# A change to a kernel

A Trainium2 kernel in Tile for eight cores. Each change is traced through the code before it is run; then its result is given, and at the end why.

## The inputs

From the reference program:

~~~python
kernel_name = 'mk_adj_preln_d1_adj_r2_12b02e'
~~~

The reference program's inputs, by name, type and shape, before any split over the cores:

~~~text
x: bfloat16 [8, 1024, 256]
adj: bfloat16 [8, 1024, 1024]
L0_gnn_W1: bfloat16 [512, 256]
L0_gnn_b1: bfloat16 [512]
L0_gnn_gamma: bfloat16 [512]
L0_gnn_beta: bfloat16 [512]
L0_gnn_W2: bfloat16 [256, 512]
L0_gnn_b2: bfloat16 [256]
~~~

## The kernel

This version passes the check below.

~~~python
from concourse import bass, mybir
import concourse.tile as tile
from concourse.masks import make_identity
from concourse.libnrt import get_dma_mask_from_physical, logical_to_physical_core_id, PhysicalAddress
F32 = mybir.dt.float32
BF16 = mybir.dt.bfloat16
I32 = mybir.dt.int32
ACT = mybir.ActivationFunctionType
OP = mybir.AluOpType
ENG = mybir.EngineType
MESH = ("core_a", "core_b", "hbm")
P = 128
KB = 8
D = 256
HID = 512
EPS = 1e-5
TINY = 1.1754944e-38
def input_shard_spec():
    return {"x": (MESH, None, None), "adj": (MESH, None, None)}
def kernel(tc, ins, outs):
    nc = tc.nc
    x, adj = ins["x"], ins["adj"]
    W1, b1 = ins["L0_gnn_W1"], ins["L0_gnn_b1"]
    gamma, beta = ins["L0_gnn_gamma"], ins["L0_gnn_beta"]
    W2, b2 = ins["L0_gnn_W2"], ins["L0_gnn_b2"]
    out = outs[0]
    out_v = out.rearrange("r (k p) d -> p r k d", p=P)
    pe, dve, act, pool = nc.tensor, nc.vector, nc.scalar, nc.gpsimd
    with (
        tc.sbuf_pool(name="sb", bufs=1) as sb,
        tc.sbuf_pool(name="wk", bufs=3) as wk,
        tc.psum_pool(name="ps", bufs=1) as ps,
    ):
        every = [sb.tile([P, 8, D], BF16, name=f"every{k}") for k in range(KB)]
        y = [sb.tile([P, D], BF16, name=f"y{k}") for k in range(KB)]
        x_sb = sb.tile([P, KB, D], BF16, name="x_sb")
        adj_sb = [sb.tile([P, KB, D], BF16, name=f"adj{q}") for q in range(4)]
        x_v = x[0].rearrange("(k p) d -> p k d", p=P)
        adj_v = adj[0].rearrange("(k p) e -> p k e", p=P)
        b1_sb = sb.tile([4, P], BF16, name="b1_sb")
        gamma_b = sb.tile([P, HID], BF16, name="gamma_b")
        w2_sb = sb.tile([P, 2, HID], BF16, name="w2_sb")
        wrow = sb.tile([P, 1024], BF16, name="wrow")
        beta_b = sb.tile([P, HID], BF16, name="beta_b")
        b2_b = sb.tile([P, D], BF16, name="b2_b")
        ident = sb.tile([P, P], BF16, name="ident")
        ones = sb.tile([P, 1], BF16, name="ones")
        epsc = sb.tile([P, 1], F32, name="epsc")
        junkw = sb.tile([P, 512], BF16, name="junkw")
        h_sb = sb.tile([P, KB, D + 8], BF16, name="h_sb")
        mv = sb.tile([P, KB, 2], F32, name="mv")
        rs = sb.tile([P, KB], F32, name="rs")
        nmr = sb.tile([P, KB], F32, name="nmr")
        H = sb.tile([P, KB, 1024], BF16, name="H")
        HT = sb.tile([P, KB, 1024], BF16, name="HT")
        deg = sb.tile([P, KB], F32, name="deg")
        Be = sb.tile([P, KB], F32, name="Be")
        m1 = sb.tile([P, KB, D], BF16, name="m1")
        Ds = sb.tile([P, KB], F32, name="Ds")
        Dr = sb.tile([P, KB], F32, name="Dr")
        Dn = sb.tile([P, KB], F32, name="Dn")
        Dnh = sb.tile([P, KB], BF16, name="Dnh")
        Dnb = sb.tile([P, 1024], F32, name="Dnb")
        vec = sb.tile([P, 4], F32, name="vec")
        w1t = sb.tile([P, 2, HID], BF16, name="w1t")
        w2g = sb.tile([P, 2, HID], BF16, name="w2g")
        w2n = sb.tile([P, 2, HID], BF16, name="w2n")
        wsum = sb.tile([P, 2], F32, name="wsum")
        wmean = sb.tile([P, 2], F32, name="wmean")
        w2c = sb.tile([P, 4, D], BF16, name="w2c")
        vcol = sb.tile([P, 2], F32, name="vcol")
        vch = sb.tile([P, 2], BF16, name="vch")
        v_b = sb.tile([P, D], F32, name="v_b")
        base = sb.tile([P, KB, D], F32, name="base")
        xb = sb.tile([P, KB, D], F32, name="xb")
        tT = sb.tile([P, 2, 1024], BF16, name="tT")
        rT = sb.tile([P, 4, 1024], BF16, name="rT")
        r2T = sb.tile([P, 4, 1024], BF16, name="r2T")
        xw2 = sb.tile([P, KB, D], BF16, name="xw2")
        mean = sb.tile([P, KB], F32, name="mean")
        var = sb.tile([P, KB], F32, name="var")
        rstd = sb.tile([P, KB], F32, name="rstd")
        m2 = sb.tile([P, KB, D], BF16, name="m2")
        Hb = lambda k, e: H[:, k, e * P : (e + 1) * P]
        b1c = lambda hb: vec[:, hb : hb + 1]
        def acc(shape, name, dt=F32):
            return ps.tile(shape, dt, name=name, tag="acc", bufs=6)
        def side(shape, name, dt=F32):
            return ps.tile(shape, dt, name=name, tag="side", bufs=2)
        def load(eng, t, src):
            eng.dma_start(out=t, in_=src)
        def bn(k):
            st = wk.tile([P, 6], F32, name="bst")
            dve.bn_stats(st[:], x_sb[:, k, :])
            return st
        def aggr(k, st):
            dve.bn_aggr(mv[:, k, :], st[:])
        def ln_root(g):
            ks = slice(g * 2, g * 2 + 2)
            act.activation(rs[:, ks], mv[:, ks, 1], ACT.Sqrt, bias=epsc[:])
        def ln_coef(g):
            ks = slice(g * 2, g * 2 + 2)
            dve.reciprocal(rs[:, ks], rs[:, ks])
            dve.scalar_tensor_tensor(nmr[:, ks], mv[:, ks, 0], -1.0, rs[:, ks], OP.mult, OP.mult)
        def norm_act(k):
            act.activation(h_sb[:, k, 0:D], x_sb[:, k, :], ACT.Relu, bias=nmr[:, k : k + 1], scale=rs[:, k : k + 1])
        def norm_dve(k):
            dve.tensor_scalar(h_sb[:, k, 0:D], x_sb[:, k, :], rs[:, k : k + 1], nmr[:, k : k + 1], OP.mult, OP.add)
            dve.tensor_scalar(h_sb[:, k, 0:D], h_sb[:, k, 0:D], 0.0, None, OP.max)
        def compare(q):
            dve.tensor_scalar(H[:, :, q * D : (q + 1) * D], adj_sb[q][:], 0.0, None, OP.not_equal)
        def transpose_load(g):
            c, e = g // 2 * 512, g % 2 * 4
            nc.sync.dma_start_transpose(out=HT[:, e : e + 4, c : c + 512], in_=adj[0, c : c + 512, e * P : (e + 4) * P])
        def transpose_compare(g):
            c, e = g // 2 * 512, g % 2 * 4
            dve.tensor_scalar(HT[:, e : e + 4, c : c + 512], HT[:, e : e + 4, c : c + 512], 0.0, None, OP.not_equal)
        sps = {}
        def s_mm(e, lo, hi):
            if lo == 0:
                sps[e] = acc([P, D + 1], "sp")
            for k in range(lo, hi):
                pe.matmul(sps[e][:], lhsT=Hb(k, e), rhs=h_sb[:, k, 0 : D + 1], start=k == 0, stop=k == KB - 1)
        def s_out(e):
            dve.tensor_scalar(deg[:, e : e + 1], sps[e][:, D : D + 1], 1.0, None, OP.max)
            dve.reciprocal(Be[:, e : e + 1], deg[:, e : e + 1])
            act.activation(m1[:, e, :], sps[e][:, 0:D], ACT.Copy, scale=Be[:, e : e + 1])
        def d_row(k):
            junk = wk.tile([P, 1024], BF16, name="djunk")
            dve.scalar_tensor_tensor(junk[:], H[:, k, :], 1.0, wrow[:], OP.mult, OP.mult, accum_out=Ds[:, k : k + 1])
        tps = {}
        def t_mm(ch, db, lo, hi):
            if lo == 0:
                tps[ch, db] = acc([P, 512], "tps")
            for e in range(lo, hi):
                pe.matmul(tps[ch, db][:], lhsT=m1[:, e, db * P : (db + 1) * P], rhs=HT[:, e, ch * 512 : (ch + 1) * 512], start=e == 0, stop=e == KB - 1)
        def t_out(ch, db):
            cs = slice(ch * 512, (ch + 1) * 512)
            dve.tensor_tensor(tT[:, db, cs], tps[ch, db][:], Dnb[:, cs], OP.mult)
        def dn_row(g):
            dps = side([P, 512], "dps")
            for j in range(4):
                k = g * 4 + j
                pe.matmul(dps[:, j * P : (j + 1) * P], lhsT=Dnh[:, k : k + 1].to_broadcast([P, P]), rhs=ident[:], start=j == 0, stop=j == 3)
            act.copy(Dnb[:, g * 512 : (g + 1) * 512], dps[:])
        def r_group(ch, hb):
            cs = slice(ch * 512, (ch + 1) * 512)
            rps = acc([P, 512], "rps")
            for db in range(2):
                pe.matmul(rps[:], lhsT=w1t[:, db, hb * P : (hb + 1) * P], rhs=tT[:, db, cs], start=db == 0, stop=db == 1)
            act.activation(rT[:, hb, cs], rps[:], ACT.Relu, bias=b1c(hb))
            dve.tensor_tensor(r2T[:, hb, cs], rT[:, hb, cs], rT[:, hb, cs], OP.mult)
        def stats(ch):
            ks = slice(ch * 4, ch * 4 + 4)
            stat = side([P, 2, 4], "stat")
            for q, src in ((0, rT), (1, r2T)):
                for j in range(4):
                    k = ch * 4 + j
                    for hb in range(4):
                        pe.matmul(stat[:, q, j : j + 1], lhsT=src[:, hb, k * P : (k + 1) * P], rhs=ones[:], start=q == 0 and j == 0 and hb == 0, stop=q == 1 and j == 3 and hb == 3)
            dve.tensor_scalar(mean[:, ks], stat[:, 0, :], 1.0 / HID, None, OP.mult)
            dve.tensor_tensor(var[:, ks], mean[:, ks], mean[:, ks], OP.mult)
            dve.scalar_tensor_tensor(var[:, ks], stat[:, 1, :], 1.0 / HID, var[:, ks], OP.mult, OP.subtract)
            dve.tensor_scalar(var[:, ks], var[:, ks], 0.0, None, OP.max)
            act.activation(rstd[:, ks], var[:, ks], ACT.Sqrt, bias=epsc[:])
            dve.reciprocal(rstd[:, ks], rstd[:, ks])
        def xw2_mm(k):
            xps = acc([P, D], "xps")
            for hb in range(4):
                pe.matmul(xps[:], lhsT=rT[:, hb, k * P : (k + 1) * P], rhs=w2c[:, hb, :], start=hb == 0, stop=hb == 3)
            return xps
        def xw2_out(k, xps):
            if k % 2 == 0:
                act.activation(xw2[:, k, :], xps[:], ACT.Copy, scale=rstd[:, k : k + 1])
            else:
                dve.tensor_scalar(xw2[:, k, :], xps[:], rstd[:, k : k + 1], None, OP.mult)
        mps = {}
        def m_mm(e, lo, hi):
            if lo == 0:
                mps[e] = (side if e == 1 else acc)([P, D], "mps")
            for k in range(lo, hi):
                pe.matmul(mps[e][:], lhsT=Hb(k, e), rhs=xw2[:, k, :], start=k == 0, stop=k == KB - 1)
        def m_out(e):
            dve.scalar_tensor_tensor(m2[:, e, :], mps[e][:], Be[:, e : e + 1], v_b[:], OP.mult, OP.add)
        with tc.manual_schedule(engines={ENG.SP, ENG.PE, ENG.DVE, ENG.Activation, ENG.Pool}):
            row = lambda v, n: v.rearrange("(o d) -> o d", o=1).to_broadcast([P, n])
            load(nc.sync, x_sb[:, 0:2, :], x_v[:, 0:2, :])
            load(nc.sync, x_sb[:, 2:4, :], x_v[:, 2:4, :])
            load(nc.sync, adj_sb[0][:], adj_v[:, :, 0:D])
            load(nc.sync, x_sb[:, 4:8, :], x_v[:, 4:8, :])
            load(nc.sync, adj_sb[1][:], adj_v[:, :, D : 2 * D])
            load(nc.sync, wrow[:], adj[0, 0:1, :].to_broadcast([P, 1024]))
            for q in range(2, 4):
                load(nc.sync, adj_sb[q][:], adj_v[:, :, q * D : (q + 1) * D])
            for g in range(4):
                transpose_load(g)
            load(nc.sync, w2_sb[:], W2.rearrange("(a p) d -> p a d", p=P))
            load(nc.sync, gamma_b[:], row(gamma, HID))
            load(nc.sync, b1_sb[:], b1.rearrange("(a p) -> a p", p=P))
            nc.sync.dma_start_transpose(out=w1t[:], in_=W1[:, :])
            load(nc.sync, beta_b[:], row(beta, HID))
            load(nc.sync, b2_b[:], row(b2, D))
            dve.memset(junkw[:], 0.0)
            dve.memset(epsc[:], EPS)
            act.activation(rstd[:, 0:1], epsc[:], ACT.Sqrt, bias=epsc[:])
            make_identity(nc, ident[:])
            pool.memset(h_sb[:, :, D : D + 1], 1.0)
            pool.memset(ones[:], 1.0)
            wps = acc([P, 512], "wps")
            for i in range(11):
                pe.matmul(wps[:], lhsT=junkw[:, 0:P], rhs=junkw[:], start=True, stop=True)
            st = {}
            st[0], st[1] = bn(0), bn(1)
            aggr(0, st[0])
            aggr(1, st[1])
            ln_root(0)
            st[2], st[3] = bn(2), bn(3)
            ln_coef(0)
            norm_act(0)
            aggr(2, st[2])
            aggr(3, st[3])
            ln_root(1)
            norm_act(1)
            compare(0)
            ln_coef(1)
            norm_act(2)
            norm_act(3)
            st[4], st[5] = bn(4), bn(5)
            aggr(4, st[4])
            aggr(5, st[5])
            ln_root(2)
            st[6], st[7] = bn(6), bn(7)
            ln_coef(2)
            norm_act(4)
            aggr(6, st[6])
            aggr(7, st[7])
            ln_root(3)
            norm_act(5)
            compare(1)
            ln_coef(3)
            norm_dve(6)
            norm_dve(7)
            for e in range(4):
                s_mm(e, 0, 4)
            for e in range(4):
                s_mm(e, 4, KB)
            compare(2)
            s_out(0)
            s_out(1)
            compare(3)
            s_out(2)
            s_out(3)
            for e in range(4, KB):
                s_mm(e, 0, KB)
                d_row(e - 4)
                s_out(e)
                if e == 4:
                    transpose_compare(0)
                if e == 6:
                    transpose_compare(1)
            dprod = []
            for k in range(5, KB):
                t = sb.tile([P, 1024], BF16, name=f"dprod{k}")
                pool.tensor_tensor(t[:], H[:, k, :], wrow[:], OP.mult)
                dprod.append(t)
            for k in range(4, 5):
                d_row(k)
            for k in range(5, KB):
                t = dprod[k - 5]
                act.activation(t[:], t[:], ACT.Copy, accum_out=Ds[:, k : k + 1])
            t_mm(0, 0, 0, 7)
            t_mm(0, 1, 0, 7)
            t_mm(0, 0, 7, 8)
            t_mm(0, 1, 7, 8)
            transpose_compare(2)
            transpose_compare(3)
            vps = acc([P, 4], "vps", BF16)
            pe.transpose(vps[:], b1_sb[:], ident[0:4, 0:4])
            act.copy(vec[:], vps[:])
            dve.tensor_scalar(Dr[:], Ds[:], TINY, None, OP.max)
            dve.reciprocal(Dr[:], Dr[:])
            dve.scalar_tensor_tensor(Dn[:], Ds[:], 0.0, Dr[:], OP.is_gt, OP.mult)
            dve.tensor_copy(Dnh[:], Dn[:])
            for a in range(2):
                dve.scalar_tensor_tensor(w2g[:, a, :], w2_sb[:, a, :], 1.0, gamma_b[:], OP.mult, OP.mult, accum_out=wsum[:, a : a + 1])
            dve.tensor_scalar(wmean[:], wsum[:], 1.0 / HID, None, OP.mult)
            for a in range(2):
                dve.tensor_scalar(w2n[:, a, :], w2g[:, a, :], wmean[:, a : a + 1], None, OP.subtract)
                nc.sync.dma_start_transpose(out=w2c[:, :, a * P : (a + 1) * P], in_=w2n[:, a, :])
            t_mm(1, 0, 0, KB)
            dn_row(0)
            dn_row(1)
            t_out(0, 0)
            t_out(0, 1)
            t_mm(1, 1, 0, KB)
            t_out(1, 0)
            t_out(1, 1)
            for a in range(2):
                t = sb.tile([P, HID], F32, name=f"vprod{a}")
                pool.tensor_tensor(t[:], w2_sb[:, a, :], beta_b[:], OP.mult)
                act.activation(t[:], t[:], ACT.Copy, accum_out=vcol[:, a : a + 1])
            act.copy(vch[:], vcol[:])
            pool.tensor_tensor(xb[:], x_sb[:], b2_b[:].unsqueeze(1).to_broadcast([P, KB, D]), OP.add)
            pool.tensor_tensor(base[:], xb[:], h_sb[:, :, 0:D], OP.add)
            for hb in range(4):
                r_group(0, hb)
            r_group(1, 0)
            r_group(1, 1)
            stats(0)
            r_group(1, 2)
            r_group(1, 3)
            for k in range(4):
                xw2_out(k, xw2_mm(k))
            stats(1)
            for k in range(4, 8):
                xw2_out(k, xw2_mm(k))
            m_mm(0, 0, 4)
            vps2 = side([P, D], "vps2")
            for a in range(2):
                pe.matmul(vps2[:, a * P : (a + 1) * P], lhsT=vch[:, a : a + 1].to_broadcast([P, P]), rhs=ident[:], start=a == 0, stop=a == 1)
            act.copy(v_b[:], vps2[:])
            m_mm(1, 0, 4)
            m_mm(2, 0, 4)
            for e in range(3):
                m_mm(e, 4, 8)
                m_out(e)
            for e in range(3, KB):
                m_mm(e, 0, KB)
                m_out(e)
            for k in range(KB):
                yps = acc([P, D], "yps")
                for e in range(KB):
                    pe.matmul(yps[:], lhsT=HT[:, e, k * P : (k + 1) * P], rhs=m2[:, e, :], start=e == 0, stop=e == KB - 1)
                dve.scalar_tensor_tensor(y[k][:], yps[:], Dn[:, k : k + 1], base[:, k, :], OP.mult, OP.add)
        with tc.collective(replica_groups=[list(range(8))], shared_outs=[t[:] for t in every], sems=KB) as cc:
            for arm in tc.SwitchCoreId([ENG.Pool, ENG.SP], n=256):
                rank = arm.logical % 8
                src = int(arm) % 128
                dst = logical_to_physical_core_id(arm.logical - rank, arm.node_id_4, trn_type="TRN2")
                if rank == 0:
                    cc.wait_entry_barrier(synchronizes=[t[:] for t in every])
                    inc = 0
                    for r in range(1, 8):
                        other = logical_to_physical_core_id(arm.logical + r, arm.node_id_4, trn_type="TRN2")
                        inc += get_dma_mask_from_physical(other, dst).bit_count()
                    for k in range(2):
                        nc.sync.dma_start(out=out_v[:, 0, k, :], in_=y[k][:])
                    for k in range(KB):
                        if k >= 2:
                            nc.sync.dma_start(out=out_v[:, 0, k, :], in_=y[k][:])
                        cc.wait_inc(cc.sems[k], inc, acquire=[every[k][:]])
                        nc.sync.dma_start(out=out_v[:, 1:8, k, :], in_=every[k][:, 1:8, :])
                else:
                    pa = PhysicalAddress.from_phys(dst, node_id=arm.node_id_4)
                    mask = get_dma_mask_from_physical(src, dst)
                    for k in range(KB):
                        cc.remote_dma(
                            every[k][:, rank, :], y[k][:], remote_sem=cc.sems[k],
                            pid=pa.pnc, routing_id=pa.rid, dma_engine_mask=mask,
                        )
~~~

## The check

Each version is built for the chip and then run in the instruction-level simulator with its race detector on. The run must end, and the outputs must be finite and agree with the reference within bounds. A version can fail by a data race, a semaphore race, a deadlock, NaN or inf, wrong values, a read of memory that it has not written, or a refusal by the build. The simulator fills memory that was never written with NaN and refuses most reads of bytes that still belong to an earlier tile. Tile gives a tile its slot at its first write; tiles of one tag take their slots in the order in which the code first writes them, while other ready work may be reordered; a deadlock over slots is found when the kernel is built.

## Change 1, to the kernel above

~~~diff
--- before.py
+++ after.py
@@ -45,7 +45,6 @@
         b2_b = sb.tile([P, D], BF16, name="b2_b")
         ident = sb.tile([P, P], BF16, name="ident")
         ones = sb.tile([P, 1], BF16, name="ones")
-        epsc = sb.tile([P, 1], F32, name="epsc")
         junkw = sb.tile([P, 512], BF16, name="junkw")
         h_sb = sb.tile([P, KB, D + 8], BF16, name="h_sb")
         mv = sb.tile([P, KB, 2], F32, name="mv")
@@ -61,12 +60,17 @@
         Dn = sb.tile([P, KB], F32, name="Dn")
         Dnh = sb.tile([P, KB], BF16, name="Dnh")
         Dnb = sb.tile([P, 1024], F32, name="Dnb")
+        Dc = sb.tile([P, 2, KB], F32, name="Dc")
+        rows = sb.tile([1, 3, HID], BF16, name="rows")
+        orow = sb.tile([1, P], BF16, name="orow")
+        half = sb.tile([P, KB], F32, name="half")
+        dprod = sb.tile([P, KB, 1024], BF16, name="dprod")
+        nwmean = sb.tile([P, 2], F32, name="nwmean")
         vec = sb.tile([P, 4], F32, name="vec")
         w1t = sb.tile([P, 2, HID], BF16, name="w1t")
         w2g = sb.tile([P, 2, HID], BF16, name="w2g")
         w2n = sb.tile([P, 2, HID], BF16, name="w2n")
         wsum = sb.tile([P, 2], F32, name="wsum")
-        wmean = sb.tile([P, 2], F32, name="wmean")
         w2c = sb.tile([P, 4, D], BF16, name="w2c")
         vcol = sb.tile([P, 2], F32, name="vcol")
         vch = sb.tile([P, 2], BF16, name="vch")
@@ -95,13 +99,11 @@
             return st
         def aggr(k, st):
             dve.bn_aggr(mv[:, k, :], st[:])
-        def ln_root(g):
-            ks = slice(g * 2, g * 2 + 2)
-            act.activation(rs[:, ks], mv[:, ks, 1], ACT.Sqrt, bias=epsc[:])
-        def ln_coef(g):
-            ks = slice(g * 2, g * 2 + 2)
-            dve.reciprocal(rs[:, ks], rs[:, ks])
-            dve.scalar_tensor_tensor(nmr[:, ks], mv[:, ks, 0], -1.0, rs[:, ks], OP.mult, OP.mult)
+        def ln_rstd(lo, hi):
+            pool.tensor_scalar(rs[:, lo:hi], mv[:, lo:hi, 1], EPS, None, OP.add)
+            pool.tensor_tensor(rs[:, lo:hi], rs[:, lo:hi], half[:, lo:hi], OP.pow)
+        def ln_bias(lo, hi):
+            pool.scalar_tensor_tensor(nmr[:, lo:hi], mv[:, lo:hi, 0], -1.0, rs[:, lo:hi], OP.mult, OP.mult)
         def norm_act(k):
             act.activation(h_sb[:, k, 0:D], x_sb[:, k, :], ACT.Relu, bias=nmr[:, k : k + 1], scale=rs[:, k : k + 1])
         def norm_dve(k):
@@ -126,8 +128,11 @@
             dve.reciprocal(Be[:, e : e + 1], deg[:, e : e + 1])
             act.activation(m1[:, e, :], sps[e][:, 0:D], ACT.Copy, scale=Be[:, e : e + 1])
         def d_row(k):
-            junk = wk.tile([P, 1024], BF16, name="djunk")
-            dve.scalar_tensor_tensor(junk[:], H[:, k, :], 1.0, wrow[:], OP.mult, OP.mult, accum_out=Ds[:, k : k + 1])
+            dve.scalar_tensor_tensor(dprod[:, k, :], H[:, k, :], 1.0, wrow[:], OP.mult, OP.mult, accum_out=Dc[:, 0, k : k + 1])
+        def d_prod(eng, k, lo=0, hi=1024):
+            eng.tensor_tensor(dprod[:, k, lo:hi], H[:, k, lo:hi], wrow[:, lo:hi], OP.mult)
+        def d_sum(k, lo=0, hi=1024):
+            act.activation(dprod[:, k, lo:hi], dprod[:, k, lo:hi], ACT.Copy, accum_out=Dc[:, lo // 512, k : k + 1])
         tps = {}
         def t_mm(ch, db, lo, hi):
             if lo == 0:
@@ -137,12 +142,12 @@
         def t_out(ch, db):
             cs = slice(ch * 512, (ch + 1) * 512)
             dve.tensor_tensor(tT[:, db, cs], tps[ch, db][:], Dnb[:, cs], OP.mult)
-        def dn_row(g):
+        def dn_row(ch):
             dps = side([P, 512], "dps")
             for j in range(4):
-                k = g * 4 + j
+                k = ch * 4 + j
                 pe.matmul(dps[:, j * P : (j + 1) * P], lhsT=Dnh[:, k : k + 1].to_broadcast([P, P]), rhs=ident[:], start=j == 0, stop=j == 3)
-            act.copy(Dnb[:, g * 512 : (g + 1) * 512], dps[:])
+            act.copy(Dnb[:, ch * 512 : (ch + 1) * 512], dps[:])
         def r_group(ch, hb):
             cs = slice(ch * 512, (ch + 1) * 512)
             rps = acc([P, 512], "rps")
@@ -161,9 +166,8 @@
             dve.tensor_scalar(mean[:, ks], stat[:, 0, :], 1.0 / HID, None, OP.mult)
             dve.tensor_tensor(var[:, ks], mean[:, ks], mean[:, ks], OP.mult)
             dve.scalar_tensor_tensor(var[:, ks], stat[:, 1, :], 1.0 / HID, var[:, ks], OP.mult, OP.subtract)
-            dve.tensor_scalar(var[:, ks], var[:, ks], 0.0, None, OP.max)
-            act.activation(rstd[:, ks], var[:, ks], ACT.Sqrt, bias=epsc[:])
-            dve.reciprocal(rstd[:, ks], rstd[:, ks])
+            dve.tensor_scalar(var[:, ks], var[:, ks], 0.0, EPS, OP.max, OP.add)
+            pool.tensor_tensor(rstd[:, ks], var[:, ks], half[:, ks], OP.pow)
         def xw2_mm(k):
             xps = acc([P, D], "xps")
             for hb in range(4):
@@ -183,123 +187,154 @@
         def m_out(e):
             dve.scalar_tensor_tensor(m2[:, e, :], mps[e][:], Be[:, e : e + 1], v_b[:], OP.mult, OP.add)
         with tc.manual_schedule(engines={ENG.SP, ENG.PE, ENG.DVE, ENG.Activation, ENG.Pool}):
-            row = lambda v, n: v.rearrange("(o d) -> o d", o=1).to_broadcast([P, n])
+            row = lambda v: v.rearrange("(o d) -> o d", o=1)
             load(nc.sync, x_sb[:, 0:2, :], x_v[:, 0:2, :])
             load(nc.sync, x_sb[:, 2:4, :], x_v[:, 2:4, :])
             load(nc.sync, adj_sb[0][:], adj_v[:, :, 0:D])
             load(nc.sync, x_sb[:, 4:8, :], x_v[:, 4:8, :])
-            load(nc.sync, adj_sb[1][:], adj_v[:, :, D : 2 * D])
-            load(nc.sync, wrow[:], adj[0, 0:1, :].to_broadcast([P, 1024]))
-            for q in range(2, 4):
+            for q in range(1, 4):
                 load(nc.sync, adj_sb[q][:], adj_v[:, :, q * D : (q + 1) * D])
-            for g in range(4):
-                transpose_load(g)
+            transpose_load(0)
+            transpose_load(1)
             load(nc.sync, w2_sb[:], W2.rearrange("(a p) d -> p a d", p=P))
-            load(nc.sync, gamma_b[:], row(gamma, HID))
-            load(nc.sync, b1_sb[:], b1.rearrange("(a p) -> a p", p=P))
+            transpose_load(2)
+            transpose_load(3)
             nc.sync.dma_start_transpose(out=w1t[:], in_=W1[:, :])
-            load(nc.sync, beta_b[:], row(beta, HID))
-            load(nc.sync, b2_b[:], row(b2, D))
+            load(nc.sync, beta_b[:], row(beta).to_broadcast([P, HID]))
+            load(nc.sync, b2_b[:], row(b2).to_broadcast([P, D]))
+            load(nc.scalar, rows[:, 0:2, :].rearrange("o a d -> o (a d)"), adj[0, 0:1, :])
+            load(nc.scalar, rows[:, 2, :], row(gamma))
+            load(nc.scalar, b1_sb[:], b1.rearrange("(a p) -> a p", p=P))
             dve.memset(junkw[:], 0.0)
-            dve.memset(epsc[:], EPS)
-            act.activation(rstd[:, 0:1], epsc[:], ACT.Sqrt, bias=epsc[:])
+            dve.memset(orow[:], 1.0)
             make_identity(nc, ident[:])
             pool.memset(h_sb[:, :, D : D + 1], 1.0)
             pool.memset(ones[:], 1.0)
-            wps = acc([P, 512], "wps")
-            for i in range(11):
-                pe.matmul(wps[:], lhsT=junkw[:, 0:P], rhs=junkw[:], start=True, stop=True)
+            pool.memset(half[:], -0.5)
+            pool.memset(Dc[:], 0.0)
+            def warm(n):
+                wps = side([P, 512], "wps")
+                for i in range(n):
+                    pe.matmul(wps[:], lhsT=junkw[:, 0:P], rhs=junkw[:], start=True, stop=True)
+            warm(6)
+            for i, (src, dst, cp) in enumerate((
+                (rows[:, 0, :], wrow[:, 0:512], act.copy),
+                (rows[:, 1, :], wrow[:, 512:1024], act.copy),
+            )):
+                bps = side([P, 512], "bps")
+                n = dst.shape[1]
+                pe.matmul(bps[:, 0:n], lhsT=orow[:], rhs=src, start=True, stop=True)
+                cp(dst, bps[:, 0:n])
+            gps = acc([P, 512], "gps")
+            pe.matmul(gps[:], lhsT=orow[:], rhs=rows[:, 2, :], start=True, stop=True)
+            vps = side([P, 4], "vps", BF16)
+            pe.transpose(vps[:], b1_sb[:], ident[0:4, 0:4])
+            dve.tensor_copy(vec[:], vps[:])
+            warm(4)
             st = {}
             st[0], st[1] = bn(0), bn(1)
             aggr(0, st[0])
             aggr(1, st[1])
-            ln_root(0)
+            ln_rstd(0, 2)
+            ln_bias(0, 2)
+            norm_act(0)
+            norm_act(1)
             st[2], st[3] = bn(2), bn(3)
-            ln_coef(0)
-            norm_act(0)
             aggr(2, st[2])
             aggr(3, st[3])
-            ln_root(1)
-            norm_act(1)
             compare(0)
-            ln_coef(1)
+            ln_rstd(2, 4)
+            st[4] = bn(4)
+            ln_bias(2, 4)
             norm_act(2)
             norm_act(3)
-            st[4], st[5] = bn(4), bn(5)
+            st[5] = bn(5)
             aggr(4, st[4])
             aggr(5, st[5])
-            ln_root(2)
-            st[6], st[7] = bn(6), bn(7)
-            ln_coef(2)
+            st[6] = bn(6)
+            ln_rstd(4, 6)
+            st[7] = bn(7)
+            ln_bias(4, 6)
             norm_act(4)
+            norm_act(5)
             aggr(6, st[6])
             aggr(7, st[7])
-            ln_root(3)
-            norm_act(5)
             compare(1)
-            ln_coef(3)
-            norm_dve(6)
+            ln_rstd(6, 8)
+            ln_bias(6, 8)
+            norm_act(6)
             norm_dve(7)
-            for e in range(4):
-                s_mm(e, 0, 4)
+            act.copy(gamma_b[:], gps[:])
+            for k in range(4):
+                s_mm(0, k, k + 1)
+                s_mm(1, k, k + 1)
+            s_mm(2, 0, 4)
+            s_mm(3, 0, 4)
             for e in range(4):
                 s_mm(e, 4, KB)
+            for k in range(5, KB):
+                d_prod(pool, k, 0, 512)
             compare(2)
             s_out(0)
             s_out(1)
             compare(3)
             s_out(2)
             s_out(3)
+            for k in range(5, KB):
+                d_prod(pool, k, 512, 1024)
+            d_prod(pool, 4)
             for e in range(4, KB):
                 s_mm(e, 0, KB)
-                d_row(e - 4)
-                s_out(e)
-                if e == 4:
-                    transpose_compare(0)
-                if e == 6:
-                    transpose_compare(1)
-            dprod = []
+            d_prod(dve, 2)
+            transpose_compare(0)
+            s_out(4)
+            d_sum(2)
+            d_prod(dve, 3)
+            s_out(5)
+            d_sum(3)
             for k in range(5, KB):
-                t = sb.tile([P, 1024], BF16, name=f"dprod{k}")
-                pool.tensor_tensor(t[:], H[:, k, :], wrow[:], OP.mult)
-                dprod.append(t)
-            for k in range(4, 5):
-                d_row(k)
+                d_sum(k, 0, 512)
+            s_out(6)
+            s_out(7)
+            transpose_compare(1)
+            d_row(0)
+            d_row(1)
             for k in range(5, KB):
-                t = dprod[k - 5]
-                act.activation(t[:], t[:], ACT.Copy, accum_out=Ds[:, k : k + 1])
-            t_mm(0, 0, 0, 7)
-            t_mm(0, 1, 0, 7)
-            t_mm(0, 0, 7, 8)
-            t_mm(0, 1, 7, 8)
+                d_sum(k, 512, 1024)
+            d_sum(4)
             transpose_compare(2)
-            transpose_compare(3)
-            vps = acc([P, 4], "vps", BF16)
-            pe.transpose(vps[:], b1_sb[:], ident[0:4, 0:4])
-            act.copy(vec[:], vps[:])
+            dve.tensor_tensor(Ds[:], Dc[:, 0, :], Dc[:, 1, :], OP.add)
             dve.tensor_scalar(Dr[:], Ds[:], TINY, None, OP.max)
             dve.reciprocal(Dr[:], Dr[:])
             dve.scalar_tensor_tensor(Dn[:], Ds[:], 0.0, Dr[:], OP.is_gt, OP.mult)
             dve.tensor_copy(Dnh[:], Dn[:])
-            for a in range(2):
-                dve.scalar_tensor_tensor(w2g[:, a, :], w2_sb[:, a, :], 1.0, gamma_b[:], OP.mult, OP.mult, accum_out=wsum[:, a : a + 1])
-            dve.tensor_scalar(wmean[:], wsum[:], 1.0 / HID, None, OP.mult)
-            for a in range(2):
-                dve.tensor_scalar(w2n[:, a, :], w2g[:, a, :], wmean[:, a : a + 1], None, OP.subtract)
-                nc.sync.dma_start_transpose(out=w2c[:, :, a * P : (a + 1) * P], in_=w2n[:, a, :])
-            t_mm(1, 0, 0, KB)
+            transpose_compare(3)
+            t_mm(0, 0, 0, 4)
+            t_mm(0, 1, 0, 4)
+            t_mm(0, 0, 4, 8)
+            t_mm(0, 1, 4, 8)
+            t_mm(1, 0, 0, 4)
+            t_mm(1, 1, 0, 4)
             dn_row(0)
-            dn_row(1)
             t_out(0, 0)
             t_out(0, 1)
-            t_mm(1, 1, 0, KB)
+            dn_row(1)
+            t_mm(1, 0, 4, 8)
+            t_mm(1, 1, 4, 8)
             t_out(1, 0)
             t_out(1, 1)
             for a in range(2):
+                pool.tensor_tensor(w2g[:, a, :], w2_sb[:, a, :], gamma_b[:], OP.mult)
+                act.activation(w2n[:, a, :], w2g[:, a, :], ACT.Copy, accum_out=wsum[:, a : a + 1])
+            act.mul(nwmean[:], wsum[:], -1.0 / HID)
+            for a in range(2):
+                act.activation(w2n[:, a, :], w2g[:, a, :], ACT.Identity, bias=nwmean[:, a : a + 1])
+                nc.sync.dma_start_transpose(out=w2c[:, :, a * P : (a + 1) * P], in_=w2n[:, a, :])
+            vprod = []
+            for a in range(2):
                 t = sb.tile([P, HID], F32, name=f"vprod{a}")
                 pool.tensor_tensor(t[:], w2_sb[:, a, :], beta_b[:], OP.mult)
-                act.activation(t[:], t[:], ACT.Copy, accum_out=vcol[:, a : a + 1])
-            act.copy(vch[:], vcol[:])
+                vprod.append(t)
             pool.tensor_tensor(xb[:], x_sb[:], b2_b[:].unsqueeze(1).to_broadcast([P, KB, D]), OP.add)
             pool.tensor_tensor(base[:], xb[:], h_sb[:, :, 0:D], OP.add)
             for hb in range(4):
@@ -309,6 +344,9 @@
             stats(0)
             r_group(1, 2)
             r_group(1, 3)
+            for a in range(2):
+                act.activation(vprod[a][:], vprod[a][:], ACT.Copy, accum_out=vcol[:, a : a + 1])
+            act.copy(vch[:], vcol[:])
             for k in range(4):
                 xw2_out(k, xw2_mm(k))
             stats(1)
~~~

### Trace

1. Hunks in order.
 - `epsc` and `wmean` are dropped. `Dc`, `rows`, `orow`, `half`, `dprod` and `nwmean` are added in SBUF.
 - `ln_root`/`ln_coef` become `ln_rstd`/`ln_bias` on Pool, over `rs`, `nmr`, `mv`, `half`.
 - `d_row` writes `dprod` and `Dc[:, 0, k]`; `d_prod` and `d_sum` are new.
 - `dn_row` only renames its argument.
 - `stats` folds EPS into `var` and raises to a power on Pool.
 - The loads are reordered, and three move to the ACT queue. `wrow` and `gamma_b` now come from one-row matmuls (tags "side" and "acc").
 - The main sequence is reordered. `w2g`/`w2n` move to Pool and ACT, and the `vcol` sums move later.

2. Removed names: does any use of `epsc` or `wmean` survive? The readers of `epsc` were `ln_root`, the Sqrt in `stats`, the memset and the first Sqrt, all deleted. `wmean` gives way to `act.mul(nwmean[:], wsum[:], -1.0 / HID)`. The old list `dprod = []` is gone too, so `dprod` inside the helpers means the new tile. The lambda `row` takes one argument, and its callers `row(beta)`, `row(b2)` and `row(gamma)` each give one. No name is left dangling.

3. Who writes each new buffer first? `half` gets `pool.memset(half[:], -0.5)` and `Dc` gets `pool.memset(Dc[:], 0.0)`, both before any `ln_rstd`. `orow` gets the DVE memset before the matmuls that use it. `rows` slots 0 and 1 come from the 1024 values of `adj[0, 0:1, :]`, and slot 2 from gamma. The view `"o a d -> o (a d)"` of [1, 2, 512] is [1, 1024], matching the source. `wrow` receives columns 0:512 and 512:1024 from two copies, so it is complete.

4. The broadcast matmuls: `lhsT=orow[:]` is [1,128] and `src` is [1,512], giving [128,512] fp32. That is 2048 bytes, exactly one bank. The Trainium skill's page on PSUM limits one matmul output to one bank, and this fills it without crossing. Multiplying by 1.0 leaves bf16 values exact, so `wrow` and `gamma_b` equal the old broadcasts.

5. Side slots, two of them, in first-write order: wps, bps, bps, vps, wps, then dps, dps, stat, stat, vps2, mps. The second bps takes the first wps slot, which needs only its six matmuls finished. vps takes the first bps slot after ACT's `cp`. The second wps takes the second bps slot after the other copy. ACT meets these copies before any norm, behind only DMA issues. Can `dve.tensor_copy(vec[:], vps[:])` block DVE for ever? It needs the transpose, which needs `b1_sb` (ACT DMA) and `ident`, neither waiting on later DVE work. The cycle is absent.

6. Acc slots, six: gps takes one, sp0 to sp3 take four, sp4 the sixth. sp5 then needs a release. `act.copy(gamma_b[:], gps[:])` follows `norm_act(6)` on ACT, which needs only DVE and Pool statistics. sp6 and sp7 need sp0 and sp1, released by `s_out(0)` and `s_out(1)`. DVE reaches those after `compare(2)`, before any work needing sp4 or later. The four tps groups need the slots of sp2 to sp5; DVE and ACT issue `s_out(2)` to `s_out(5)` without waiting on t_mm. Then rps tiles use sp6 and sp7, and after `t_out` the tps slots return. At `r_group(0, 0)` all four t_out calls precede in DVE order. No slot waits on itself.

7. Does interleaving `s_mm(0, k, k + 1)` with `s_mm(1, k, k + 1)` disturb accumulation? `lo == 0` allocates once at k=0; start is true only at k=0, and stop at k=7 in the later `s_mm(e, 4, KB)`. The two tiles lie in different banks, and the PSUM page confines a first matmul's clearing to its own bank. The sums survive. The same holds for t_mm in halves 0 to 4 and 4 to 8.

8. Degree sums by column. Rows 0 and 1: `d_row` writes `Dc[:, 0, k]`. Rows 2 and 3: DVE product, then `d_sum(k)` with lo=0 writes index 0. Row 4: Pool product and index 0. Rows 5 to 7: halves, with `lo // 512` equal to 0 then 1. Index 1 for rows 0 to 4 stays zero from the memset. So `Ds = Dc[:,0] + Dc[:,1]` is the full sum in every column. In `dprod` the products are 0/1 times a bf16 value, so the rounding loses nothing.

9. Cross-engine order around this block. Pool's first halves need H columns 0:512, from `compare(0)` and `compare(1)`; the second halves need `compare(2)` and `compare(3)`. ACT: m1 of 4, sum 2, m1 of 5, sum 3, three half sums, m1 of 6 and 7, the other halves, sum 4. DVE: product 2, transpose_compare(0), s_out(4), product 3, s_out(5) to s_out(7), then the rest, and lastly the `Ds` add. Each ACT wait points to DVE or Pool work that does not wait on later ACT work. DVE's `Ds` add waits on ACT's sum 4, whose product Pool makes from compares that DVE has already issued.

10. Is the new normalisation the same function? `rs = (var + EPS)` then `pow` with -0.5 is 1/sqrt(var+EPS). `nmr = -mean * rs` as before. In `stats`, `OP.max` with 0.0 then `OP.add` with EPS keeps the base positive, so no NaN arises. Values read by `norm_act` come from Pool through tracked tiles. The GPSIMD page warns that consecutive Pool instructions do not synchronise the cores; here each partition reads only its own, and tile dependencies cover the rest.

11. Legality on Pool: operands of `rs`, `mv`, `nmr`, `var`, `rstd` and `half` are all SBUF, none PSUM. Whether Pool takes `scalar_tensor_tensor` and `OP.pow` is a matter on which the Trainium skill does not say. This remains a residual build risk, with no printed line against it.

12. The weight path: Pool writes `w2g` in bf16, ACT copies it to `w2n` with fp32 `wsum`, then `Identity` with bias `nwmean` = -mean rewrites `w2n`. This equals subtraction of the mean, now the mean of the rounded products, a tiny difference. The transpose DMA reads `w2n` after the rewrite. All transposes stay on the sync queue, so the two-stream corruption in the DMA page does not arise; the ACT loads are plain.

13. bst slots, three: st4, st5, then aggr(4) and aggr(5) before st6; never more than three live. At the tail Pool does w2g, vprod, xb, base, then `rstd`. None of those needs `xw2_out`, so `stats` is served. `vcol` precedes `vch`, which precedes vps2.

14. Space: growth is about 3 KiB for `rows` plus 4 KiB for products (16 KiB against 6 + 6 before). The total lies near 190 KB, well under the usable 208 KiB.

15. Weighing: no slot cycle, unwritten read or wrong sum was found. The riskiest new access is the read of `Dc[:, 1, :]` for rows 0 to 4, closed by `pool.memset(Dc[:], 0.0)`. What is left is operator support on Pool. The version is forecast to pass.

Verdict before the run: it passes the check (chance of passing: 83 in 100).

### Result

The version was refused by the build.

~~~text
ValueError: I-233: Engine Pool is invalid for TensorScalarPtr instruction. Must be DVE. A scalar_tensor_tensor runs only on the Vector engine (DVE), and the compiler refuses the program. Use nc.vector.scalar_tensor_tensor
~~~

## Trying a fix

The message refuses a TensorScalarPtr instruction on engine Pool: a `scalar_tensor_tensor` runs only on DVE. The sole printed call on Pool is in `ln_bias`, the line `pool.scalar_tensor_tensor(nmr[:, lo:hi], mv[:, lo:hi, 0], -1.0, ...)`, which the change put in place of the DVE call in `ln_coef`. Trace step 11 named this operation and left its support open. The other `scalar_tensor_tensor` calls are all on `dve`. The repair must still give `nmr = -mean * rs` with operations Pool may run. Naming DVE would do, but it would take back the move of the statistics to Pool. Two Pool instructions keep it: a `tensor_scalar` by -1.0 into `nmr`, then a `tensor_tensor` with `rs`, the same two kinds that `ln_rstd` issues.

~~~diff
--- before.py
+++ after.py
@@ -104,5 +104,6 @@
             pool.tensor_tensor(rs[:, lo:hi], rs[:, lo:hi], half[:, lo:hi], OP.pow)
         def ln_bias(lo, hi):
-            pool.scalar_tensor_tensor(nmr[:, lo:hi], mv[:, lo:hi, 0], -1.0, rs[:, lo:hi], OP.mult, OP.mult)
+            pool.tensor_scalar(nmr[:, lo:hi], mv[:, lo:hi, 0], -1.0, None, OP.mult)
+            pool.tensor_tensor(nmr[:, lo:hi], nmr[:, lo:hi], rs[:, lo:hi], OP.mult)
         def norm_act(k):
             act.activation(h_sb[:, k, 0:D], x_sb[:, k, :], ACT.Relu, bias=nmr[:, k : k + 1], scale=rs[:, k : k + 1])
~~~

No `scalar_tensor_tensor` is left on Pool. Negation is exact in fp32, so `nmr` keeps its value. Both instructions cover the same partitions, Tile orders the second after the first, and no tile, slot or byte is added. Pool's new work waits only on `mv` and `rs`, as before, so no cycle appears. The remaining risk is a fault that the refusal hid, chiefly `OP.pow` in a Pool `tensor_tensor`, or a later race. A pass is more likely than not. Chance of passing: 84 in 100.

The patched version passed the check.

The passing run confirms that Pool takes the split product and that no second fault was hidden behind the refusal; `OP.pow` in a Pool `tensor_tensor` was accepted too. It does not separate the two new lines from each other, and the patched version was not run on a chip. The patch cures the fault for the check. It gives up only the fused form: one instruction becomes two, both on Pool, and no other printed line needs mending.

## Why change 1 failed

The deciding rule comes from the build's own message: the fused operation belongs to the Vector engine alone, whatever its operands. The small SBUF columns used here are legal for Pool in themselves; the instruction form is what is refused. Before the change these lines were protected by the engine they named, since `ln_coef` issued the operation through `dve`. The product stays the same when it is split, because multiplying by -1.0 is exact.

On a chip. The build refuses this version, so no program exists and nothing reaches a chip.

The trace in hindsight. Step 11 is where the forecast went wrong. It reached the right line, asked "Whether Pool takes `scalar_tensor_tensor` and `OP.pow`", and closed the question as a residual risk "with no printed line against it", so the absence of a rule became a pass. The diff showed the engine switch: the removed `ln_coef` used `dve.scalar_tensor_tensor`, and every other call of that operation that the change keeps stayed on `dve`, while the compute calls printed on `pool` before the change were `tensor_tensor` and memsets. That is a strong sign but not the rule, which takes knowledge of the builder's list of engines or its message. Of the step's two doubts, the power was harmless: the patched version keeps it on Pool and passes.

Step 2 counts the memset of `epsc` among its readers, but the memset was its writer; no use of the name survives, so nothing turns on it.

Step 14 is right, though it does not show how its total is reached. `dprod` is 8 x 1024 x 2 bytes = 16 KiB; the removed `djunk` buffers (3 x 2 KiB) and three product tiles (3 x 2 KiB) free 12 KiB, a growth of 4 KiB, and `rows` adds 3 KiB. The SBUF tiles of the failing version add up to about 185 KiB per partition, which is the stated 190 KB.

To carry over. When a change moves an instruction from the Vector engine to Pool, check for each instruction form whether Pool may run it at all; a fused `scalar_tensor_tensor` may not, by the build's message, while `tensor_scalar` and `tensor_tensor` on SBUF operands passed here.
